# A change to a kernel

A Trainium2 kernel in raw Bass. Each change is traced through the code before it is run; then its result is given, and at the end why.

## The inputs

From the reference program:

~~~python
kernel_name = 'mk_flamingo_gated_d4_seqx_r8_1e69f1'
~~~

The reference program's inputs, by name, type and shape:

~~~text
x: float32 [16, 128, 128]
ctx_1024: float32 [16, 128, 128]
mask_BxS2_if1: int32 [16, 128]
mask_BxSxS2_if1: int32 [16, 128, 128]
mask_BxS2_bk1: bool [16, 128]
g_xattn: float32 [4]
g_ffn: float32 [4]
L0_xattn_Wq: float32 [128, 128]
L0_xattn_bq: float32 [128]
L0_xattn_Wk: float32 [128, 128]
L0_xattn_bk: float32 [128]
L0_xattn_Wv: float32 [128, 128]
L0_xattn_bv: float32 [128]
L0_xattn_Wo: float32 [128, 128]
L0_xattn_bo: float32 [128]
L0_ffn_gate_w: float32 [128, 8]
L0_ffn_bias: float32 [8]
L0_ffn_up_w: float32 [8, 128, 512]
L0_ffn_up_b: float32 [8, 512]
L0_ffn_down_w: float32 [8, 512, 128]
L0_ffn_down_b: float32 [8, 128]
L0_ffn_sw_up: float32 [128, 512]
L0_ffn_sb_up: float32 [512]
L0_ffn_sw_down: float32 [512, 128]
L0_ffn_sb_down: float32 [128]
L1_xattn_Wq: float32 [128, 128]
L1_xattn_bq: float32 [128]
L1_xattn_Wk: float32 [128, 128]
L1_xattn_bk: float32 [128]
L1_xattn_Wv: float32 [128, 128]
L1_xattn_bv: float32 [128]
L1_xattn_Wo: float32 [128, 128]
L1_xattn_bo: float32 [128]
L1_ffn_ln_gamma: float32 [128]
L1_ffn_ln_beta: float32 [128]
L1_ffn_fc1_q: int32 [128, 512]
L1_ffn_fc1_scales: float32 [1, 512]
L1_ffn_fc1_bias: float32 [512]
L1_ffn_fc2_q: int32 [512, 128]
L1_ffn_fc2_scales: float32 [4, 128]
L1_ffn_fc2_bias: float32 [128]
L2_xattn_Wq: float32 [128, 128]
L2_xattn_Wk: float32 [128, 128]
L2_xattn_Wv: float32 [128, 128]
L2_xattn_Wo: float32 [128, 128]
L2_ffn_w_gate: float32 [384, 128]
L2_ffn_w_up: float32 [384, 128]
L2_ffn_w_down: float32 [128, 384]
L3_xattn_Wq: float32 [128, 128]
L3_xattn_Wk: float32 [128, 128]
L3_xattn_Wv: float32 [128, 128]
L3_xattn_Wo: float32 [128, 128]
L3_ffn_rhs: float32 [128, 128]
~~~

## The kernel

This version passes the check below. Parts that the changes do not touch are left out, as marked.

~~~python
from contextlib import ExitStack
import numpy as np
import concourse.bass as bass
from concourse import mybir
F32 = mybir.dt.float32
F16 = mybir.dt.float16
I32 = mybir.dt.int32
U8 = mybir.dt.uint8
ACT = mybir.ActivationFunctionType
ALU = mybir.AluOpType
AX = mybir.AxisListType
ABSMAX = bass.bass_isa.ReduceOp.absmax
P = 128
NB = 16
NL = 4
NH = 16
DK = 8
NC = 4
CT = 512
BC = NB // NC
NG = 4
NE = 9
NI = 4
BIG = 32768.0
MASK_ROW, MAX_ROW = 3, 7
ROUND = 12582912.0
EPS = 1e-5
R_GATES, R_GBIAS, R_PRIO, R_BV, R_BO = 0, 8, 16, 24, 536
R_B2, R_S2, R_N = 1048, 1176, 1688
# ... lines 30 to 39 stand in the diff
    return UNITS * L, NB * L, NC * L
class SelfOrder:
    def __init__(self, engine, sem):
        self.engine, self.sem, self.n, self.base = engine, sem, 0, 0
    def __call__(self, ins):
        self.n += 1
        ins.then_inc(self.sem, 1)
        self.engine.wait_ge(self.sem, self.base + self.n)
# ... lines 48 to 53 left out
def flamingo(nc, a, out):
    with ExitStack() as ctx:
        def sb(name, shape, dt=F32):
            return ctx.enter_context(nc.sbuf_tensor(name, shape, dt))
        def sem(name):
            return ctx.enter_context(nc.semaphore(name))
        def sems(name, n=NL):
            return [sem(f"{name}{i}") for i in range(n)]
        bank = [ctx.enter_context(nc.psum_tensor(f"bank{i}", [P, CT], F32)) for i in range(8)]
        X = sb("X", [P, NB, P])
        XN = sb("XN", [P, NB, P])
        XT = sb("XT", [P, 2, NB, P], F16)
        XTH, XTL = XT[:, 0], XT[:, 1]
        XT32 = XT[:].rearrange("p s b t -> p (s b t)").bitcast(F32)
        CTH = sb("CTH", [P, NB, P], F16)
        CTL = sb("CTL", [P, NB, P], F16)
# ... lines 70 to 76 stand in the diff
        COLS = sb("COLS", [P, C_N])
        DB = sb("DB", [NE, P])
# ... lines 79 to 85 stand in the diff
        ID = sb("ID", [P, P])
        IDH = sb("IDH", [P, P], F16)
        IDB = sb("IDB", [P, P], F16)
        MV = sb("MV", [P, NB, 2])
        ST6 = sb("ST6", [P, NB, 6])
        RSTD = sb("RSTD", [P, NB])
# ... lines 92 to 97 stand in the diff
        AMR = sb("AMR", [P, A_N])
        SC = sb("SC", [P, A_N])
        DS = sb("DS", [P, A_N])
        SMALL = sb("SMALL", [P, 320])
        GWH = sb("GWH", [P, 8], F16)
        GWL = sb("GWL", [P, 8], F16)
# ... lines 104 to 107 left out
        DK_ = sb("DK_", [P, 8])
        HS = sb("HS", [P, 2, NE])
        EXPERTS = sb("EXPERTS", [P, NE, NI + 1])
        EXPERT = sb("EXPERT", [P, 2, NI + 1])
        TG = sb("TG", [P, 8])
# ... lines 113 to 115 left out
        MKH = sb("MKH", [NB, 2, P], F16)
# ... lines 117 to 120 left out
        def region(at, n, dt=F32):
            v = REGION[:, at:at + n]
            return v if dt == F32 else v.bitcast(dt)
        UPH = region(0, 2304, F16).rearrange("p (e i) -> p e i", e=NE)
        UPL = region(2304, 2304, F16).rearrange("p (e i) -> p e i", e=NE)
        DNH = region(4608, 2304, F16).rearrange("p (e i) -> p e i", e=NE)
        DNL = region(6912, 2304, F16).rearrange("p (e i) -> p e i", e=NE)
        G = region(9216, 4096).rearrange("p (s i t) -> p s i t", s=2, i=NI)
        GH = region(13312, 2048, F16).rearrange("p (s i t) -> p s i t", s=2, i=NI)
        GL = region(15360, 2048, F16).rearrange("p (s i t) -> p s i t", s=2, i=NI)
        ACC = region(17408, 2048).rearrange("p (b h) -> p b h", b=NB)
        W9T = region(9216, 1024)
        UPRAW = region(9216, 4608).rearrange("p (e i) -> p e i", e=NE)
        DNRAW = region(13824, 4608).rearrange("p (e i) -> p e i", e=NE)
# ... lines 135 to 142 stand in the diff
        RQ = region(128, 128)
        RQH = region(256, 64, F16)
        RQT = region(320, 64, F16)
        RSG = region(384, 128)
# ... lines 147 to 153 stand in the diff
        qscr = nc.dram_tensor("qscr", (NC, P, NG * CT), F16, kind="Internal").ap()
        mscr = nc.dram_tensor("mscr", (2, NC, CT), F16, kind="Internal").ap()
        ld_w, ld_ctx, ld_x, ld_small, ld_wo, ld_moe, ld_l2 = (
            sem(n) for n in ("ld_w", "ld_ctx", "ld_x", "ld_small", "ld_wo", "ld_moe", "ld_l2"))
        ld_mask, ld_fc, ld_rhs = sem("ld_mask"), sem("ld_fc"), sem("ld_rhs")
        scr_init, mask_put, mask_rows = sem("scr_init"), sem("mask_put"), sem("mask_rows")
        ident = sem("ident")
        am_local, am_all, scales = sem("am_local"), sem("am_all"), sem("scales")
        tanh_done = sem("tanh_done")
        ctx_hi, ctx_lo, w_hi, w_lo = sem("ctx_hi"), sem("ctx_lo"), sem("w_hi"), sem("w_lo")
        moe_hi, moe_lo = sem("moe_hi"), sem("moe_lo")
        mask_ready = sem("mask_ready")
        l2_deq, l2_tr, l2_cp = sem("l2_deq"), sem("l2_tr"), sem("l2_cp")
        kp_mm, kp_sum, kp_lo = sem("kp_mm"), sem("kp_sum"), sem("kp_lo")
        kp_put = sems("kp_put", 2)
        v_mm, v_out, v_ones = sem("v_mm"), sem("v_out"), sem("v_ones")
        xn_ready, xt_mm, xt_hi, xt_lo = (sems(n, 9) for n in ("xn_ready", "xt_mm", "xt_hi", "xt_lo"))
        q_mm, q_sum, q_lo, q_put = sem("q_mm"), sem("q_sum"), sem("q_lo"), sem("q_put")
        stack_in, max_in = sems("stack_in", 4), sems("max_in", 2)
# ... lines 173 to 179 stand in the diff
            sem(n) for n in ("gl_mm", "sig_done", "w9_ready", "w9t_mm", "w9t_cp", "bias_mm", "acc_init"))
        lg_ready, gh_done, l2_norm = sem("lg_ready"), sem("gh_done"), sem("l2_norm")
        up_mm, gelu_done, split_done, dn_mm, comb_done = (
            sem(n) for n in ("up_mm", "gelu_done", "split_done", "dn_mm", "comb_done"))
        moe_done = sem("moe_done")
        fc_ready, h_sum, f1_mm, silu_done, f2_mm, f2_out = (
            sem(n) for n in ("fc_ready", "h_sum", "f1_mm", "silu_done", "f2_mm", "f2_out"))
        gm_part, gm_all = sem("gm_part"), sem("gm_all")
        gu_mm, gu_cp, gq_done, gate_r, sig2, o_q, d_mm, d_out = (
            sem(n) for n in ("gu_mm", "gu_cp", "gq_done", "gate_r", "sig2", "o_q", "d_mm", "d_out"))
        r_q, r_mm, r_cp, z_mm, z_out, stored = (
            sem(n) for n in ("r_q", "r_mm", "r_cp", "z_mm", "z_out", "stored"))
        expert_cp = sem("expert_cp")
        dve_self, pool_self = sem("dve_self"), sem("pool_self")
        block = ctx.enter_context(nc.Block())
        @block.sync
        def _(sp):
            sp.dma_start(WRAW, a["watt"]).then_inc(ld_w, 16)
            sp.dma_start(CRAW, a["ctx_t"]).then_inc(ld_ctx, 16)
# ... lines 199 to 201 left out
            sp.dma_start(X[:], a["x"]).then_inc(ld_x, 16)
# ... lines 203 to 206 left out
            sp.dma_start(WO[:], a["wo"]).then_inc(ld_wo, 16)
            def put_parts(scr, chunk, slot, parts, done):
                dst = scr[chunk].rearrange("(m r) (g t) -> r m g t", r=4, g=NG)
                for row, part in enumerate(parts):
                    sp.dma_start(dst[row], part[:, slot, :]).then_inc(done, 16)
# ... lines 212 to 218 left out
            for L in range(NL):
                units0, batches0, chunks0 = earlier(L)
# ... lines 221 to 229 left out
                def load(c, i):
                    cols = slice(P * i, P * (i + 1))
                    for side, src in enumerate((kscr[L * NC + c], qscr[c])):
                        sp.dma_start(STK[:, side, i, :].rearrange("p (g t) -> p g t", g=NG),
                                     src.rearrange("p (g t) -> p g t", g=NG)[:, :, cols]
                                     ).then_inc(stack_in[i], 16)
                def put_max(b, i):
                    sp.wait_ge(nm_lo, batches0 + b + 1)
                    for part in range(2):
                        dst = STK[MAX_ROW + 4 * part:P:32, 1, i % 4, :].rearrange("p (g t) -> p g t", g=NG)
                        sp.dma_start(dst, NHL[:, i % 2, part, :]).then_inc(max_in[i % 2], 16)
# ... lines 241 to 243 left out
                with sp.Fori(0, NC - 1) as c:
                    for i in range(BC):
                        put_max(4 * c + (i + 1), i + 1)
                        sp.wait_ge(st_done, units0 + 16 * c + 4 * (i + 1))
# ... lines 248 to 256 left out
        def _(pool):
            order = SelfOrder(pool, pool_self)
            for scr, name, n in ((qscr, "q_const", 4 * NC), (kscr, "k_const", 4 * NL * NC)):
                dst = scr.rearrange("c (j i r) t -> r (c j) i t", j=4, r=4)[3]
                pool.dma_start(dst, a[name].rearrange("(o r) t -> o r t", o=1).to_broadcast((n, DK, NG * CT))
# ... lines 262 to 264 left out
            order(pool.memset(ID[:], 0.0))
            order(pool.affine_select(out=ID[:], in_=ID[:], compare_op=ALU.not_equal, fill=1.0, base=0,
                                     pattern=[[-1, P]], channel_multiplier=1))
            pool.tensor_copy(IDH[:], ID[:]).then_inc(ident, 1)
            pool.tensor_scalar(IDB[:], ID[:], BIG, 1.0, ALU.mult, ALU.mult).then_inc(ident, 1)
# ... lines 270 to 275 stand in the diff
            pool.wait_ge(mask_ready, 2)
            pool.wait_ge(scr_init, 32)
            pool.dma_start(mscr.rearrange("i c (b t) -> (c b) i t", b=BC), MKH[:]).then_inc(mask_put, 16)
            pool.wait_ge(mask_put, 16)
            for i, L in enumerate((1, 3)):
                for c in range(NC):
                    dst = kscr[L * NC + c].rearrange("(j r) (g t) -> r j g t", r=32, g=NG)[MASK_ROW]
                    src = mscr[i:i + 1, c:c + 1, :].to_broadcast((4, NG, CT))
                    pool.dma_start(dst, src).then_inc(mask_rows, 16)
            def residual_bias(L):
                pool.wait_ge(xn_ready[2 * L], NB)
                gbo = SMALL[:, 192:320]
                order(pool.tensor_scalar(gbo, ROWS[:, R_BO + P * L:R_BO + P * (L + 1)], TG[:, L:L + 1], 1.0,
                                         ALU.mult, ALU.mult))
                pool.tensor_tensor(X[:], X[:], gbo.rearrange("p (o d) -> p o d", o=1).to_broadcast((P, NB, P)),
# ... lines 291 to 295 left out
            pool.dma_start(FC2I, a["fc2_q"]).then_inc(ld_fc, 16)
            pool.dma_start(MRAW, a["mask2"]).then_inc(ld_fc, 16)
            residual_bias(1)
            pool.wait_ge(ld_fc, 48)
            pool.tensor_scalar(FC1[:], FC1I, -128.0, None, ALU.add).then_inc(fc_ready, 1)
# ... lines 301 to 307 stand in the diff
                pool.partition_all_reduce(SCAL[:, 8 + i:9 + i], SCAL[:, i:i + 1], P, ABSMAX).then_inc(gm_all, 1)
        @block.tensor
        def _(pe):
            def product3(dst, wh, wl, xh, xl, start=True, stop=True):
                pe.matmul(dst, wh, xh, start=start, stop=False)
                pe.matmul(dst, wh, xl, start=False, stop=False)
                return pe.matmul(dst, wl, xh, start=False, stop=stop)
            def norm_transposes(i, src, stage=6):
                for c in range(NC):
# ... lines 317 to 319 left out
                    for b in range(BC):
                        mm = pe.transpose(bank[stage + c % 2][:, P * b:P * (b + 1)], src[:, BC * c + b, :], ID[:])
                    mm.then_inc(xt_mm[i], 1)
            pe.wait_ge(ident, 2)
            pe.wait_ge(l2_deq, 1)
            for m in range(9):
                if m >= 8:
                    pe.wait_ge(l2_cp, 1)
                mm = pe.transpose(bank[6 + m // 4 % 2][:, P * (m % 4):P * (m % 4 + 1)],
                                  L2Q[:, P * m:P * (m + 1)], ID[:])
                if m % 4 == 3 or m == 8:
                    mm.then_inc(l2_tr, 1)
            pe.wait_ge(w_lo, 9)
            pe.wait_ge(ctx_lo, NC)
            def keys(c):
                for L in range(NL):
                    if live(0, 4 * c + (L - 2), 99):
# ... lines 337 to 340 left out
            with pe.Fori(1, NC) as c:
                keys(c)
            def some_values(it):
                for u in range(2):
                    if live(1, it, 99):
                        pe.wait_ge(v_out, 2 * it + (u - 1))
                    b = 2 * it + u
# ... lines 348 to 350 left out
            with pe.Fori(1, NB // 2) as it:
                some_values(it)
            def attention(L):
                units0, batches0, chunks0 = earlier(L)
                norm_transposes(2 * L, XN)
                for c in range(NC):
                    pe.wait_ge(xt_lo[2 * L], c + 1)
                    if c >= 2:
                        pe.wait_ge(q_sum, chunks0 + c - 1)
# ... lines 360 to 371 stand in the diff
                        cols = slice(P * g, P * (g + 1))
                        if L == 2:
                            pe.matmul(dst[:, cols], IDB[:], MB[:, b, :], start=True, stop=False)
# ... lines 375 to 386 stand in the diff
                        cols = slice(P * g, P * (g + 1))
                        if L == 2:
                            pe.matmul(dst[:, cols], MB[:, b, :], IDB[:], start=True, stop=False)
# ... lines 390 to 438 stand in the diff
                pe.wait_ge(xt_lo[1], NC)
                for b in range(NB):
                    mm = product3(bank[0][:, 8 * b:8 * b + 8], XTH[:, b, :], XTL[:, b, :], GWH[:], GWL[:])
                mm.then_inc(gl_mm, 1)
                pe.wait_ge(w9_ready, 1)
                for c in range(NC):
                    if c >= 2:
                        pe.wait_ge(w9t_cp, c - 1)
                    for b in range(BC):
                        mm = pe.transpose(bank[6 + c % 2][0:NE, P * b:P * (b + 1)], W9[:, BC * c + b, :], ID[:])
                    mm.then_inc(w9t_mm, 1)
# ... lines 450 to 452 left out
                    for b in range(BC):
                        mm = pe.matmul(bank[4 + c % 2][:, P * b:P * (b + 1)],
                                       W9T[0:NE, CT * (c % 2) + P * b:CT * (c % 2) + P * (b + 1)], DB[:],
                                       start=True, stop=True)
                    mm.then_inc(bias_mm, 1)
                def up(e, n, c):
                    for i in range(NI):
                        if live(1, n, 99):
# ... lines 461 to 464 left out
                def down(e, n, c):
# ... lines 466 to 470 left out
                    for t in range(BC):
                        tok = slice(P * t, P * (t + 1))
                        for i in range(NI):
                            w = slice(P * i, P * (i + 1))
                            mm = product3(bank[4 + s][:, tok], GH[:, s, i, tok], GL[:, s, i, tok],
                                          DNH[:, e, w], DNL[:, e, w], start=i == 0, stop=i == NI - 1)
                    mm.then_inc(dn_mm, 1)
# ... lines 478 to 504 left out
            def second(c):
# ... lines 506 to 508 left out
                for t in range(BC):
                    for i in range(NI):
                        mm = pe.matmul(bank[4 + c % 2][:, P * t:P * (t + 1)], G[:, c % 2, i, P * t:P * (t + 1)],
                                       FC2[:, i, :], start=i == 0, stop=i == NI - 1)
                mm.then_inc(f2_mm, 1)
            def fixed_point_mlp():
# ... lines 515 to 525 left out
                for b in range(NB):
                    if b >= 2:
                        pe.wait_ge(d_out, b - 1)
                    for i in range(3):
                        mm = pe.matmul(bank[4 + b % 2][:, 0:P], GT[:, i, P * b:P * (b + 1)], WL2T[:, 6 + i, :],
                                       start=i == 0, stop=i == 2)
                    mm.then_inc(d_mm, 1)
            def int8_product():
                pe.wait_ge(r_q, 1)
                pe.transpose(bank[0][:].bitcast(F16)[:, 0:P], RQH, IDH[:]).then_inc(r_mm, 1)
                pe.matmul(bank[1][:, 0:P], SCAL[:, 20:21].to_broadcast((P, P)), ID[:], start=True, stop=True
                          ).then_inc(r_mm, 1)
                for c in range(NC):
# ... lines 539 to 541 left out
                    for b in range(BC):
                        mm = pe.transpose(bank[6 + c % 2][:].bitcast(F16)[:, P * b:P * (b + 1)], XQH[:, BC * c + b, :], IDH[:])
                    mm.then_inc(xt_mm[7], 1)
# ... lines 545 to 559 left out
        def _(act):
            act.wait_ge(scales, 1)
            for c in range(NC):
                act.activation(CTH[:, BC * c:BC * (c + 1), :].rearrange("p b t -> p (b t)"), CRAW[:, CT * c:CT * (c + 1)],
                               ACT.Identity, scale=SC[:, A_CTX:A_CTX + 1]).then_inc(ctx_hi, 1)
            for m in range(9):
                mats = slice(m, m + 1) if m < 8 else slice(8, 12)
                act.activation(WAH[:, mats, :], WRAW[:, mats, :], ACT.Identity, scale=SC[:, m:m + 1]).then_inc(w_hi, 1)
            act.wait_ge(ld_small, 48)
            act.activation(TG[:], ROWS[:, R_GATES:R_GATES + 8], ACT.Tanh).then_inc(tanh_done, 1)
            for i in range(3):
# ... lines 571 to 573 left out
                act.copy(WL2T[:, m:m + n, :].rearrange("p m o -> p (m o)"), bank[6 + i % 2][:, 0:P * n]).then_inc(l2_cp, 1)
            def key_sums(c):
                for L in range(NL):
                    act.wait_ge(kp_mm, 4 * c + (L + 1))
                    if live(0, 4 * c + (L - 2), 99):
                        act.wait_ge(kp_lo, 4 * c + (L - 1))
                    act.activation(PJ[:, L % 2, :], bank[L % 2][:], ACT.Identity, bias=COLS[:, C_BK + L:C_BK + L + 1],
                                   scale=DK_[:, L:L + 1]).then_inc(kp_sum, 1)
            key_sums(0)
            with act.Fori(1, NC) as c:
                key_sums(c)
            act.wait_ge(scales, 2)
            act.activation(GWH[:], COLS[:, C_GW:C_GW + 8], ACT.Identity, scale=SC[:, A_GW:A_GW + 1]).then_inc(moe_hi, 1)
            for e in range(NE):
                act.activation(UPH[:, e, :], UPRAW[:, e, :], ACT.Identity, scale=SC[:, A_UP + e:A_UP + e + 1]
                               ).then_inc(moe_hi, 1)
                act.activation(DNH[:, e, :], DNRAW[:, e, :], ACT.Identity, scale=SC[:, A_DN + e:A_DN + e + 1]
                               ).then_inc(moe_hi, 1)
            def norm_hi(i):
                for c in range(NC):
                    act.wait_ge(xt_mm[i], c + 1)
                    act.copy(XTH[:, BC * c:BC * (c + 1), :].rearrange("p b t -> p (b t)"), bank[6 + c % 2][:]
                             ).then_inc(xt_hi[i], 1)
            def attention(L):
                units0, batches0, chunks0 = earlier(L)
                norm_hi(2 * L)
                for c in range(NC):
                    act.wait_ge(q_mm, chunks0 + c + 1)
                    if c >= 2:
# ... lines 603 to 638 stand in the diff
                act.activation(SIG[:], LG[:], ACT.Sigmoid).then_inc(sig_done, 1)
                for c in range(NC):
                    act.wait_ge(w9t_mm, c + 1)
                    if c >= 2:
                        act.wait_ge(bias_mm, c - 1)
                    act.copy(W9T[0:NE, CT * (c % 2):CT * (c % 2 + 1)], bank[6 + c % 2][0:NE, :]).then_inc(w9t_cp, 1)
                def turn(e, n0, slot):
                    act.copy(EXPERT[:, slot, :], EXPERTS[:, e, :]).then_inc(expert_cp, 1)
                    act.wait_ge(expert_cp, e + 1)
                    for c in range(NC):
                        n = n0 + c
                        for i in range(NI):
                            act.wait_ge(up_mm, n * 4 + (i + 1))
                            if live(2, n, 99):
                                act.wait_ge(split_done, n * 4 + (i - 7))
                            act.activation(G[:, c % 2, i, :], bank[i][:], ACT.Gelu, bias=EXPERT[:, slot, i:i + 1],
                                           scale=EXPERT[:, slot, NI:NI + 1]).then_inc(gelu_done, 1)
                turn(0, 0, 0)
                with act.Fori(0, NE // 2) as pair:
                    for slot in (1, 0):
                        e = 2 * pair + (2 - slot)
                        turn(e, e * 4, slot)
            def quantised_mlp():
                for c in range(NC):
# ... lines 663 to 665 left out
                    act.activation(H32[:, c % 2, :], bank[6 + c % 2][:], ACT.Identity, bias=COLS[:, C_BETA:C_BETA + 1],
                                   scale=COLS[:, C_GAMMA:C_GAMMA + 1]).then_inc(h_sum, 1)
                for c in range(NC):
                    for i in range(NI):
# ... lines 670 to 672 left out
                        act.activation(G[:, c % 2, i, :], bank[i][:], ACT.Silu, bias=COLS[:, C_B1 + i:C_B1 + i + 1],
                                       scale=COLS[:, C_S1 + i:C_S1 + i + 1]).then_inc(silu_done, 1)
            def fixed_point_mlp():
                for c in range(NC):
                    act.wait_ge(xt_mm[5], c + 1)
                    act.copy(XT32[:, CT * c:CT * (c + 1)], bank[6 + c % 2][:]).then_inc(xt_lo[5], 1)
                for m in range(6):
                    dst = GT if m < 3 else UT
                    for c in range(NC):
                        n = 4 * m + c
                        act.wait_ge(gu_mm, n + 1)
                        act.copy(dst[:, m % 3, CT * c:CT * (c + 1)], bank[n % 4][:]).then_inc(gu_cp, 1)
# ... lines 685 to 687 left out
            def int8_product():
                act.wait_ge(r_mm, 1)
                act.copy(RQT, bank[0][:].bitcast(F16)[:, 0:P]).then_inc(r_cp, 1)
# ... lines 691 to 703 left out
        def _(dve):
# ... lines 705 to 712 left out
            def low(dst, src, scale, hi):
                return dve.scalar_tensor_tensor(out=dst, in0=src, scalar=scale, in1=hi, op0=ALU.mult, op1=ALU.subtract)
# ... lines 715 to 720 left out
            dve.tensor_reduce(AM[:, A_CTX:A_CTX + 1], CRAW, AX.X, ALU.max, apply_absolute_value=True).then_inc(am_local, 1)
# ... lines 722 to 729 left out
            for m in range(9):
                mats = slice(m, m + 1) if m < 8 else slice(8, 12)
                dve.wait_ge(w_hi, m + 1)
                low(flat(WAL[:, mats, :]), flat(WRAW[:, mats, :]), SC[:, m:m + 1], flat(WAH[:, mats, :])).then_inc(w_lo, 1)
            dve.wait_ge(ld_mask, 32)
            dve.tensor_scalar(MKH[:, 0, :], MKI[:], 0.0, -BIG, ALU.is_equal, ALU.mult).then_inc(mask_ready, 1)
            dve.tensor_scalar(MKH[:, 1, :], MK8, 0.0, -BIG, ALU.is_equal, ALU.mult).then_inc(mask_ready, 1)
# ... lines 737 to 765 left out
            with dve.Fori(0, NB // 2) as it:
                for u in range(2):
                    dve.wait_ge(v_mm, 2 * it + (u + 1))
# ... lines 769 to 791 left out
            low(GWL[:], COLS[:, C_GW:C_GW + 8], SC[:, A_GW:A_GW + 1], GWH[:]).then_inc(moe_lo, 1)
            for e in range(NE):
                dve.wait_ge(moe_hi, 2 * e + 3)
                low(UPL[:, e, :], UPRAW[:, e, :], SC[:, A_UP + e:A_UP + e + 1], UPH[:, e, :]).then_inc(moe_lo, 1)
                low(DNL[:, e, :], DNRAW[:, e, :], SC[:, A_DN + e:A_DN + e + 1], DNH[:, e, :]).then_inc(moe_lo, 1)
            def stats(src, mv, batches):
# ... lines 798 to 800 left out
                for b in batches:
                    ins = dve.bn_aggr(mv[:, b, :], ST6[:, b, :])
                return ins
            def inverse_root(mv):
# ... lines 805 to 807 left out
                order(dve.tensor_scalar(y.bitcast(I32), y.bitcast(I32), -1.0, float(0x5F3759DF), ALU.mult, ALU.add))
# ... lines 809 to 812 left out
            def normalise(dst, src, mv, ready):
                for b in range(NB):
                    dve.tensor_scalar(dst[:, b, :], src[:, b, :], mv[:, b, 0:1], RSTD[:, b:b + 1],
# ... lines 816 to 819 left out
                    dve.tensor_tensor(flat(XTL[:, BC * c:BC * (c + 1), :]), bank[6 + c % 2][:],
                                      flat(XTH[:, BC * c:BC * (c + 1), :]), ALU.subtract).then_inc(xt_lo[i], 1)
            def attention(L):
                units0, batches0, chunks0 = earlier(L)
                inverse_root(MV)
# ... lines 825 to 831 stand in the diff
                norm_lo(2 * L)
                for c in range(NC):
                    s = c % 2
                    dve.wait_ge(q_sum, chunks0 + c + 1)
                    if c >= 2:
                        dve.wait_ge(q_put, 48 * chunks0 + 48 * (c - 1))
                    order(dve.tensor_copy(PJH[:, s, :], PJ[:, s, :]))
# ... lines 839 to 894 stand in the diff
                normalise(XN, X, MV, xn_ready[1])
                norm_lo(1)
                def each(ap, n=8):
                    return ap.rearrange("p (b o) -> p b o", o=1).to_broadcast((P, NB, n))
# ... lines 899 to 901 left out
                prio = ROWS[:, R_PRIO:R_PRIO + 8].rearrange("p (o e) -> p o e", o=1).to_broadcast((P, NB, 8))
                bias = ROWS[:, R_GBIAS:R_GBIAS + 8].rearrange("p (o e) -> p o e", o=1).to_broadcast((P, NB, 8))
# ... lines 904 to 910 left out
                for _ in range(2):
                    order(dve.tensor_reduce(m, lg, AX.X, ALU.max))
                    order(dve.tensor_tensor(key, lg, each(m), ALU.is_equal))
                    order(dve.tensor_tensor(key, key, prio, ALU.mult))
                    order(dve.tensor_reduce(m, key, AX.X, ALU.max))
                    order(dve.tensor_tensor(key, key, each(m), ALU.is_equal))
# ... lines 917 to 1010 left out
            def fixed_point_mlp():
                part = [0]
                def global_max(pieces):
# ... lines 1014 to 1016 left out
                    dve.tensor_reduce(SCAL[:, i:i + 1], SCAL[:, 16:16 + len(pieces)], AX.X, ALU.max).then_inc(gm_part, 1)
# ... lines 1018 to 1035 left out
                dve.tensor_reduce(SCAL[:, 1:2], SCAL[:, 16:19], AX.X, ALU.max).then_inc(gm_part, 1)
# ... lines 1037 to 1043 left out
                dve.tensor_reduce(SCAL[:, 2:3], SCAL[:, 16:19], AX.X, ALU.max).then_inc(gm_part, 1)
# ... lines 1045 to 1073 left out
            def int8_product():
# ... lines 1075 to 1094 left out
                dve.tensor_scalar(RSG, bank[1][:, 0:P], TG[:, 7:8], None, ALU.mult).then_inc(r_cp, 1)
                dve.wait_ge(r_cp, 2)
                for b in range(NB):
# ... lines 1098 to 1100 left out
                    dve.tensor_tensor(X[:, b, :], X[:, b, :], ON[:, b % 2, :], ALU.add).then_inc(z_out, 1)
            for put in kp_put:
                dve.wait_ge(put, 48 * NC * 2)
            dve.wait_ge(ld_x, 16)
# ... lines 1105 to 1114 left out
def _laid_out(x):
# ... lines 1116 to 1119 left out
    def w(L, name):
        v = np.asarray(x[f"L{L}_xattn_W{name}"])
        return v.T if t[L] else v
    def b(L, name):
        return np.asarray(x[f"L{L}_xattn_b{name}"]) if L < 2 else np.zeros(P, f)
    def row(*parts):
        return np.concatenate([np.asarray(p).reshape(-1) for p in parts]).reshape(1, -1)
    qk = [w(L, n)[:, perm] for n in "qk" for L in range(NL)]
    v = [w(L, "v") for L in range(NL)]
    up = np.concatenate([x["L0_ffn_up_w"], x["L0_ffn_sw_up"][None]])
    dn = np.concatenate([x["L0_ffn_down_w"], x["L0_ffn_sw_down"][None]])
    ub = np.concatenate([x["L0_ffn_up_b"], x["L0_ffn_sb_up"][None]])
    cols = ([b(L, "q")[perm] for L in range(NL)] + [b(L, "k")[perm] for L in range(NL)]
            + list(ub.reshape(NE * NI, P)) + list(x["L1_ffn_fc1_scales"].reshape(NI, P))
            + list(x["L1_ffn_fc1_bias"].reshape(NI, P)) + [x["L1_ffn_ln_gamma"], x["L1_ffn_ln_beta"]]
            + list(np.asarray(x["L0_ffn_gate_w"]).T))
    const = {side: np.zeros((DK, NG * CT), np.float16) for side in "qk"}
    const["q"][0] = BIG
    const["k"][1:3] = BIG
    return {
        "watt": np.stack(qk + v, 1),
        "ctx_t": x["ctx_1024"].transpose(2, 0, 1).reshape(P, NB * P),
        "x": x["x"].transpose(1, 0, 2),
        "cols": np.stack(cols, 1),
        "rows": row(x["g_xattn"], x["g_ffn"], x["L0_ffn_bias"], np.arange(8, 0, -1, dtype=f),
                    *[b(L, "v") for L in range(NL)], *[b(L, "o") for L in range(NL)],
                    x["L1_ffn_fc2_bias"], x["L1_ffn_fc2_scales"]),
        "down_b": np.concatenate([x["L0_ffn_down_b"], x["L0_ffn_sb_down"][None]]),
        "up_w": up.transpose(1, 0, 2),
# ... lines 1149 to 1155 stand in the diff
        "mask1": x["mask_BxS2_if1"],
        "mask2": x["mask_BxSxS2_if1"].transpose(1, 0, 2),
        "mask3": np.asarray(x["mask_BxS2_bk1"]).view(np.int32),
        "q_const": const["q"],
        "k_const": const["k"],
    }
def kernel(**inputs):
# ... lines 1163 to 1165 left out
    arrays = {k: np.ascontiguousarray(v) for k, v in _laid_out({k: np.asarray(v) for k, v in inputs.items()}).items()}
# ... lines 1167 to 1172 left out
~~~

## The check

Each version is built for the chip and then run in the instruction-level simulator with its race detector on. The run must end, and the outputs must be finite and agree with the reference within bounds. A version can fail by a data race, a semaphore race, a deadlock, NaN or inf, wrong values, a read of memory that it has not written, or a refusal by the build. The simulator fills memory that was never written with NaN and refuses most reads of bytes that still belong to an earlier tile.

## Change 1, to the kernel above

~~~diff
--- before.py
+++ after.py
@@ -30,10 +30,14 @@
 C_BQ, C_BK, C_UB, C_S1, C_B1, C_GAMMA, C_BETA, C_GW, C_N = 0, 4, 8, 44, 48, 52, 53, 54, 62
 A_Q, A_K, A_V, A_CTX, A_UP, A_DN, A_GW, A_UB, A_N = 0, 4, 8, 9, 10, 19, 28, 29, 38
 UNITS = NB * 4
+VA_N = NB * NL * NH * (DK + 1)
 ST_LAG, PV_LAG = 9, 10
 NT_LAG, L_LAG = 5, 6
-REC_LAG, ON_LAG, OT_LAG, Y_LAG, STAT_LAG = 13, 14, 16, 18, 19
+OC_LAG, T_LAG, REC_LAG, ON_LAG, OT_LAG, Y_LAG, STAT_LAG = 13, 15, 15, 16, 18, 19, 20
 STEPS = 4 * (NB - 1) + STAT_LAG + 1
+def due(n, lag):
+    b, off = divmod(n - lag, 4)
+    return b if off == 0 and 0 <= b < NB else None
 def live(lo, v, hi):
     return lo <= v < hi if isinstance(v, int) else True
 def earlier(L):
@@ -70,7 +74,8 @@
         WAH = sb("WAH", [P, 12, P], F16)
         WAL = sb("WAL", [P, 12, P], F16)
         WO = sb("WO", [P, NL, P])
-        VA = sb("VA", [P, NB, NL * NH, DK + 1])
+        VAF = sb("VAF", [P, VA_N + 32])
+        VA = VAF[:, 0:VA_N].rearrange("p (b h d) -> p b h d", b=NB, h=NL * NH)
         STK = sb("STK", [P, 2, 4, CT], F16)
         PR = sb("PR", [P, 4, CT])
         ROWS = sb("ROWS", [P, R_N])
@@ -79,7 +84,6 @@
         PJ = sb("PJ", [P, 2, CT])
         PJH = sb("PJH", [P, 2, CT], F16)
         PJL = sb("PJL", [P, 2, CT], F16)
-        MB = sb("MB", [P, NB, P], F16)
         FC1 = sb("FC1", [P, CT], F16)
         FC2 = sb("FC2", [P, NI, P])
         WL2T = sb("WL2T", [P, 9, P])
@@ -92,6 +96,7 @@
         NM = sb("NM", [P, 2, NH])
         NHL = sb("NHL", [NH, 2, 2, P], F16)
         REC = sb("REC", [P, 2, NH])
+        OC = sb("OC", [P, 2, CT])
         ON = sb("ON", [P, 2, P])
         OT = sb("OT", [P, 2, P])
         AM = sb("AM", [P, A_N])
@@ -135,8 +140,9 @@
         FC1I = region(0, 512, I32)
         FC2I = region(512, 512, I32)
         MRAW = region(1024, 2048, I32).rearrange("p (b k) -> p b k", b=NB)
-        XN2 = region(17408, 2048).rearrange("p (b h) -> p b h", b=NB)
+        XN2 = region(4096, 2048).rearrange("p (b h) -> p b h", b=NB)
         H32 = region(3072, 1024).rearrange("p (s t) -> p s t", s=2)
+        MB = region(18432, 1024, F16).rearrange("p (b k) -> p b k", b=NB)
         GT = region(0, 6144).rearrange("p (o t) -> p o t", o=3)
         UT = region(6144, 6144).rearrange("p (o t) -> p o t", o=3)
         TT = region(12288, 6144).rearrange("p (o t) -> p o t", o=3)
@@ -147,7 +153,7 @@
         XQH = region(1024, 1024, F16).rearrange("p (b h) -> p b h", b=NB)
         XQT = region(2048, 1024, F16).rearrange("p (b h) -> p b h", b=NB)
         WRAW = PR[:].rearrange("p s t -> p (s t)")[:, 0:12 * P].rearrange("p (m o) -> p m o", m=12)
-        CRAW = VA[:].rearrange("p b h d -> p (b h d)")[:, 0:NB * P]
+        CRAW = VAF[:, 0:NB * P]
         L2RAW = STK[:].rearrange("p a s t -> p (a s t)").bitcast(F32)[:, 0:9 * P]
         L2Q = PR[:].rearrange("p s t -> p (s t)")[:, 0:9 * P]
         kscr = nc.dram_tensor("kscr", (NL * NC, P, NG * CT), F16, kind="Internal").ap()
@@ -173,7 +179,8 @@
         s_done, max_done, nt_done, nm_hi, nm_lo = (
             sem(n) for n in ("s_done", "max_done", "nt_done", "nm_hi", "nm_lo"))
         st_done, exp_done, pv_done = sem("st_done"), sem("exp_done"), sem("pv_done")
-        rec_done, on_done, ot_done, ot_cp = (sem(n) for n in ("rec_done", "on_done", "ot_done", "ot_cp"))
+        oc_cp, t_mm, rec_done, on_done, ot_done, ot_cp = (
+            sem(n) for n in ("oc_cp", "t_mm", "rec_done", "on_done", "ot_done", "ot_cp"))
         y_done, x_done, xb_done, st6_done, mv_done = (
             sem(n) for n in ("y_done", "x_done", "xb_done", "st6_done", "mv_done"))
         gl_mm, sig_done, w9_ready, w9t_mm, w9t_cp, bias_mm, acc_init = (
@@ -270,6 +277,7 @@
             pool.wait_ge(am_local, 1)
             pool.partition_all_reduce(AMR[:, 0:A_UP], AM[:, 0:A_UP], P, ABSMAX).then_inc(am_all, 1)
             pool.wait_ge(ctx_lo, NC)
+            order(pool.memset(VAF[:, VA_N:], 0.0))
             pool.memset(VA[:, :, :, DK:DK + 1], 1.0).then_inc(v_ones, 1)
             pool.wait_ge(am_local, 2)
             pool.partition_all_reduce(AMR[:, A_UP:], AM[:, A_UP:], P, ABSMAX).then_inc(am_all, 1)
@@ -301,7 +309,7 @@
             order(pool.tensor_scalar(FC2[:].rearrange("p i o -> p (i o)"), FC2I, -128.0, None, ALU.add))
             order(pool.tensor_tensor(FC2[:].rearrange("p i o -> p (i o)"), FC2[:].rearrange("p i o -> p (i o)"),
                                      ROWS[:, R_S2:R_S2 + CT], ALU.mult))
-            order(pool.tensor_scalar(MB[:], MRAW, 0.0, -BIG, ALU.is_equal, ALU.mult))
+            order(pool.tensor_scalar(MB, MRAW, 0.0, -BIG, ALU.is_equal, ALU.mult))
             pool.memset(SCAL[:, 31:32], 0.0).then_inc(fc_ready, 1)
             for i in range(5):
                 pool.wait_ge(gm_part, i + 1)
@@ -360,12 +368,13 @@
                     product3(bank[4 + c % 2][:], WAH[:, L, :], WAL[:, L, :],
                              XTH[:, BC * c:BC * (c + 1), :], XTL[:, BC * c:BC * (c + 1), :]).then_inc(q_mm, 1)
                 pe.wait_ge(q_sum, chunks0 + NC)
-                def scores(n, k, b):
-                    j, slot = k % 4, k // 4 % 4
-                    dst = bank[k % 2]
+                def scores(n):
+                    b, j = divmod(n, 4)
+                    slot = b % 4
+                    dst = bank[n % 2]
                     if j == 0:
-                        pe.wait_ge(stack_in[slot], 8 * batches0 + (b - slot) * 8 + 32)
-                    if live(2, n, UNITS):
+                        pe.wait_ge(stack_in[slot], 8 * batches0 + 32 * (b // 4 + 1))
+                    if n >= 2:
                         pe.wait_ge(max_done, units0 + n - 1)
                     rows = slice(32 * j, 32 * (j + 1))
                     for g in range(NG):
@@ -375,12 +384,13 @@
                         mm = pe.matmul(dst[:, cols], STK[rows, 1, slot, cols], STK[rows, 0, slot, cols],
                                        start=L != 2, stop=True)
                     mm.then_inc(s_done, 1)
-                def shifted(n, k, b):
-                    j, slot = k % 4, k // 4 % 4
-                    dst = bank[2 + k % 2]
+                def shifted(n):
+                    b, j = divmod(n, 4)
+                    slot = b % 4
+                    dst = bank[2 + n % 2]
                     if j == 0:
-                        pe.wait_ge(max_in[slot % 2], 16 * batches0 + (b - slot % 2) * 16 + 32)
-                    if live(2, n, UNITS):
+                        pe.wait_ge(max_in[b % 2], 16 * batches0 + 32 * (b // 2 + 1))
+                    if n >= 2:
                         pe.wait_ge(exp_done, units0 + n - 1)
                     rows = slice(32 * j, 32 * (j + 1))
                     for g in range(NG):
@@ -390,49 +400,49 @@
                         mm = pe.matmul(dst[:, cols], STK[rows, 0, slot, cols], STK[rows, 1, slot, cols],
                                        start=L != 2, stop=True)
                     mm.then_inc(st_done, 1)
-                def values(n, k, b):
-                    j = k % 4
-                    o = bank[4 + k // 4 % 2]
+                def values(n):
+                    b, j = divmod(n, 4)
                     pe.wait_ge(exp_done, units0 + n + 1)
-                    if j == 0 and live(2, b, NB):
-                        pe.wait_ge(on_done, batches0 + b - 1)
+                    if j == 0 and b >= 2:
+                        pe.wait_ge(oc_cp, batches0 + b - 1)
                     for g in range(NG):
-                        h = NG * g + j
-                        mm = pe.matmul(o[:, (DK + 1) * h:(DK + 1) * (h + 1)], PR[:, j, P * g:P * (g + 1)],
-                                       VA[:, b, L * NH + h, :], start=True, stop=True)
+                        at = ((b * NL + L) * NH + NG * g + j) * (DK + 1)
+                        mm = pe.matmul(bank[4 + b % 2][32 * g:32 * (g + 1), P * j:P * (j + 1)],
+                                       VAF[:, at:at + 32], PR[:, j, P * g:P * (g + 1)], start=True, stop=True)
                     mm.then_inc(pv_done, 1)
-                def step(k, n0, b0):
-                    n = n0 + k
-                    if live(0, n, UNITS):
-                        scores(n, k, b0 + k // 4)
-                    b = b0 + (k - NT_LAG) // 4
-                    if (k - NT_LAG) % 4 == 0 and live(0, b, NB):
+                for n in range(STEPS):
+                    b = due(n, OT_LAG)
+                    if b is not None:
+                        pe.wait_ge(on_done, batches0 + b + 1)
+                        pe.wait_ge(nm_lo, batches0 + min(b + 4, NB))
+                        if b >= 1:
+                            pe.wait_ge(x_done, batches0 + b)
+                        pe.transpose(bank[7][:, P:2 * P], ON[:, b % 2, :], ID[:]).then_inc(ot_done, 1)
+                    if n < UNITS:
+                        scores(n)
+                    if 0 <= n - ST_LAG < UNITS:
+                        shifted(n - ST_LAG)
+                    if 0 <= n - PV_LAG < UNITS:
+                        values(n - PV_LAG)
+                    b = due(n, T_LAG)
+                    if b is not None:
+                        pe.wait_ge(oc_cp, batches0 + b + 1)
+                        if b >= 1:
+                            pe.wait_ge(on_done, batches0 + b)
+                        for j in range(4):
+                            mm = pe.transpose(bank[6][:, P * j:P * (j + 1)], OC[:, b % 2, P * j:P * (j + 1)], ID[:])
+                        mm.then_inc(t_mm, 1)
+                    b = due(n, NT_LAG)
+                    if b is not None:
                         pe.wait_ge(max_done, units0 + b * 4 + 4)
-                        if live(1, b, NB):
-                            pe.wait_ge(nm_lo, batches0 + b)
-                        pe.transpose(bank[6][0:NH, 0:P], NM[:, (k - NT_LAG) // 4 % 2, :], ID[:]).then_inc(nt_done, 1)
-                    if live(0, n - ST_LAG, UNITS):
-                        shifted(n - ST_LAG, k - ST_LAG, b0 + (k - ST_LAG) // 4)
-                    if live(0, n - PV_LAG, UNITS):
-                        values(n - PV_LAG, k - PV_LAG, b0 + (k - PV_LAG) // 4)
-                    b = b0 + (k - OT_LAG) // 4
-                    if (k - OT_LAG) % 4 == 0 and live(0, b, NB):
-                        pe.wait_ge(on_done, batches0 + b + 1)
-                        if live(1, b, NB):
-                            pe.wait_ge(x_done, batches0 + b)
-                        pe.transpose(bank[7][:, 0:P], ON[:, (k - OT_LAG) // 4 % 2, :], ID[:]).then_inc(ot_done, 1)
-                    b = b0 + (k - Y_LAG) // 4
-                    if (k - Y_LAG) % 4 == 0 and live(0, b, NB):
+                        if b >= 4:
+                            pe.wait_ge(x_done, batches0 + b - 3)
+                        pe.transpose(bank[7][0:NH, 0:P], NM[:, b % 2, :], ID[:]).then_inc(nt_done, 1)
+                    b = due(n, Y_LAG)
+                    if b is not None:
                         pe.wait_ge(ot_cp, batches0 + b + 1)
-                        pe.matmul(bank[7][:, 0:P], OT[:, (k - Y_LAG) // 4 % 2, :], WO[:, L, :], start=True, stop=True
+                        pe.matmul(bank[7][:, 2 * P:3 * P], OT[:, b % 2, :], WO[:, L, :], start=True, stop=True
                                   ).then_inc(y_done, 1)
-                for n in range(32):
-                    step(n % 16, n - n % 16, (n - n % 16) // 4)
-                with pe.Fori(2, 4) as it:
-                    for k in range(16):
-                        step(k, it * 16, it * 4)
-                for n in range(16 * 4, STEPS):
-                    step(n % 16, n - n % 16, (n - n % 16) // 4)
             def experts():
                 norm_transposes(1, XN)
                 pe.wait_ge(moe_lo, 2 * NE + 1)
@@ -603,36 +613,33 @@
                         act.wait_ge(q_lo, chunks0 + c - 1)
                     act.activation(PJ[:, c % 2, :], bank[4 + c % 2][:], ACT.Identity, bias=COLS[:, C_BQ + L:C_BQ + L + 1],
                                    scale=DS[:, A_Q + L:A_Q + L + 1]).then_inc(q_sum, 1)
-                def step(k, n0, b0):
-                    n = n0 + k
-                    b = b0 + (k - L_LAG) // 4
-                    if (k - L_LAG) % 4 == 0 and live(0, b, NB):
-                        i = (k - L_LAG) // 4 % 2
+                for n in range(STEPS):
+                    b = due(n, L_LAG)
+                    if b is not None:
                         act.wait_ge(nt_done, batches0 + b + 1)
-                        if live(2, b, NB):
-                            act.wait_ge(max_in[i], 16 * batches0 + (b - i) * 16)
-                        act.activation(NHL[:, i, 0, :], bank[6][0:NH, 0:P], ACT.Copy, scale=1.0 / BIG
+                        if b >= 2:
+                            act.wait_ge(max_in[b % 2], 16 * batches0 + 32 * (b // 2))
+                        act.activation(NHL[:, b % 2, 0, :], bank[7][0:NH, 0:P], ACT.Copy, scale=1.0 / BIG
                                        ).then_inc(nm_hi, 1)
+                    b = due(n, OT_LAG)
+                    if b is not None:
+                        act.wait_ge(ot_done, batches0 + b + 1)
+                        if b >= 2:
+                            act.wait_ge(y_done, batches0 + b - 1)
+                        act.copy(OT[:, b % 2, :], bank[7][:, P:2 * P]).then_inc(ot_cp, 1)
                     m = n - ST_LAG
-                    if live(0, m, UNITS):
+                    if 0 <= m < UNITS:
                         act.wait_ge(st_done, units0 + m + 1)
-                        if live(4, m, UNITS):
+                        if m >= 4:
                             act.wait_ge(pv_done, units0 + m - 3)
-                        act.activation(PR[:, (k - ST_LAG) % 4, :], bank[2 + (k - ST_LAG) % 2][:], ACT.Exp,
-                                       scale=float(DK) ** -0.5).then_inc(exp_done, 1)
-                    b = b0 + (k - OT_LAG) // 4
-                    if (k - OT_LAG) % 4 == 0 and live(0, b, NB):
-                        act.wait_ge(ot_done, batches0 + b + 1)
-                        if live(2, b, NB):
-                            act.wait_ge(y_done, batches0 + b - 1)
-                        act.copy(OT[:, (k - OT_LAG) // 4 % 2, :], bank[7][:, 0:P]).then_inc(ot_cp, 1)
-                for n in range(32):
-                    step(n % 16, n - n % 16, (n - n % 16) // 4)
-                with act.Fori(2, 4) as it:
-                    for k in range(16):
-                        step(k, it * 16, it * 4)
-                for n in range(16 * 4, STEPS):
-                    step(n % 16, n - n % 16, (n - n % 16) // 4)
+                        act.activation(PR[:, m % 4, :], bank[2 + m % 2][:], ACT.Exp, scale=float(DK) ** -0.5
+                                       ).then_inc(exp_done, 1)
+                    b = due(n, OC_LAG)
+                    if b is not None:
+                        act.wait_ge(pv_done, units0 + b * 4 + 4)
+                        if b >= 2:
+                            act.wait_ge(t_mm, batches0 + b - 1)
+                        act.copy(OC[:, b % 2, :], bank[4 + b % 2][:]).then_inc(oc_cp, 1)
             def experts():
                 norm_hi(1)
                 act.wait_ge(lg_ready, 1)
@@ -825,7 +832,7 @@
                 if L == 2:
                     dve.wait_ge(fc_ready, 2)
                     keep = SMALL[:, 64:64 + NB]
-                    order(dve.tensor_reduce(keep, MB[:], AX.X, ALU.max))
+                    order(dve.tensor_reduce(keep, MB, AX.X, ALU.max))
                     order(dve.tensor_scalar(keep, keep, 0.0, None, ALU.is_equal))
                     order(dve.tensor_tensor(RSTD[:], RSTD[:], keep, ALU.mult))
                 normalise(XN, X, MV, xn_ready[2 * L])
@@ -839,56 +846,44 @@
                     dve.tensor_tensor(PJL[:, s, :], PJ[:, s, :], PJH[:, s, :], ALU.subtract).then_inc(q_lo, 1)
                 if L < 2:
                     dve.wait_ge(xb_done, L + 1)
-                def step(k, n0, b0):
-                    n = n0 + k
-                    b = b0 + (k - L_LAG) // 4
-                    if (k - L_LAG) % 4 == 0 and live(0, b, NB):
-                        i = (k - L_LAG) // 4 % 2
+                heads = bank[6][:].rearrange("p (h d) -> p h d", d=32)
+                for n in range(STEPS):
+                    b = due(n, L_LAG)
+                    if b is not None:
                         dve.wait_ge(nm_hi, batches0 + b + 1)
-                        low(NHL[:, i, 1, :], bank[6][0:NH, 0:P], 1.0 / BIG, NHL[:, i, 0, :]).then_inc(nm_lo, 1)
-                    b = b0 + (k - STAT_LAG) // 4
-                    if (k - STAT_LAG) % 4 == 0 and live(0, b, NB):
+                        low(NHL[:, b % 2, 1, :], bank[7][0:NH, 0:P], 1.0 / BIG, NHL[:, b % 2, 0, :]).then_inc(nm_lo, 1)
+                    b = due(n, STAT_LAG)
+                    if b is not None:
                         dve.wait_ge(x_done, batches0 + b + 1)
-                        dve.wait_ge(ld_x, 16)
                         dve.bn_stats(ST6[:, b, :], X[:, b, :]).then_inc(st6_done, 1)
-                    if live(0, n, UNITS):
-                        j, par = k % 4, k // 4 % 2
+                    if n < UNITS:
+                        b, j = divmod(n, 4)
                         dve.wait_ge(s_done, units0 + n + 1)
-                        if j == 0 and live(2, b0 + k // 4, NB):
-                            dve.wait_ge(nt_done, batches0 + b0 + (k // 4 - 1))
-                        dve.tensor_reduce(NM[:, par, 4 * j:4 * j + 4], bank[k % 2][:].rearrange("p (g t) -> p g t", g=NG),
+                        if j == 0 and b >= 2:
+                            dve.wait_ge(nt_done, batches0 + b - 1)
+                        dve.tensor_reduce(NM[:, b % 2, 4 * j:4 * j + 4], bank[n % 2][:].rearrange("p (g t) -> p g t", g=NG),
                                           AX.X, ALU.max, negate=True).then_inc(max_done, 1)
-                    b = b0 + (k - REC_LAG) // 4
-                    if (k - REC_LAG) % 4 == 0 and live(0, b, NB):
-                        i = (k - REC_LAG) // 4 % 2
-                        o = bank[4 + i][:, 0:NH * (DK + 1)].rearrange("p (h d) -> p h d", d=DK + 1)
-                        dve.wait_ge(pv_done, units0 + b * 4 + 4)
-                        dve.reciprocal(REC[:, i, :], o[:, :, DK]).then_inc(rec_done, 1)
-                    b = b0 + (k - ON_LAG) // 4
-                    if (k - ON_LAG) % 4 == 0 and live(0, b, NB):
-                        i = (k - ON_LAG) // 4 % 2
-                        o = bank[4 + i][:, 0:NH * (DK + 1)].rearrange("p (h d) -> p h d", d=DK + 1)
+                    b = due(n, STAT_LAG)
+                    if b is not None:
+                        dve.wait_ge(st6_done, batches0 + b + 1)
+                        dve.bn_aggr(MV[:, b, :], ST6[:, b, :]).then_inc(mv_done, 1)
+                    b = due(n, REC_LAG)
+                    if b is not None:
+                        dve.wait_ge(t_mm, batches0 + b + 1)
+                        dve.reciprocal(REC[:, b % 2, :], heads[:, :, DK]).then_inc(rec_done, 1)
+                    b = due(n, ON_LAG)
+                    if b is not None:
                         dve.wait_ge(rec_done, batches0 + b + 1)
-                        if live(2, b, NB):
+                        if b >= 2:
                             dve.wait_ge(ot_done, batches0 + b - 1)
-                        dve.tensor_tensor(ON[:, i, :].rearrange("p (h d) -> p h d", d=DK), o[:, :, 0:DK],
-                                          REC[:, i, :].rearrange("p (h o) -> p h o", o=1).to_broadcast((P, NH, DK)),
+                        dve.tensor_tensor(ON[:, b % 2, :].rearrange("p (h d) -> p h d", d=DK), heads[:, :, 0:DK],
+                                          REC[:, b % 2, :].rearrange("p (h o) -> p h o", o=1).to_broadcast((P, NH, DK)),
                                           ALU.mult).then_inc(on_done, 1)
-                    b = b0 + (k - Y_LAG) // 4
-                    if (k - Y_LAG) % 4 == 0 and live(0, b, NB):
+                    b = due(n, Y_LAG)
+                    if b is not None:
                         dve.wait_ge(y_done, batches0 + b + 1)
-                        dve.scalar_tensor_tensor(out=X[:, b, :], in0=bank[7][:, 0:P], scalar=TG[:, L:L + 1],
+                        dve.scalar_tensor_tensor(out=X[:, b, :], in0=bank[7][:, 2 * P:3 * P], scalar=TG[:, L:L + 1],
                                                  in1=X[:, b, :], op0=ALU.mult, op1=ALU.add).then_inc(x_done, 1)
-                for n in range(32):
-                    step(n % 16, n - n % 16, (n - n % 16) // 4)
-                with dve.Fori(2, 4) as it:
-                    for k in range(16):
-                        step(k, it * 16, it * 4)
-                for n in range(16 * 4, STEPS):
-                    step(n % 16, n - n % 16, (n - n % 16) // 4)
-                    b = n - 16 * 4
-                    dve.wait_ge(st6_done, batches0 + b + 1)
-                    dve.bn_aggr(MV[:, b, :], ST6[:, b, :]).then_inc(mv_done, 1)
                 dve.wait_ge(mv_done, batches0 + NB)
             def experts():
                 inverse_root(MV)
@@ -1149,7 +1144,7 @@
         "down_w": dn.reshape(NE, NI, P, P).transpose(2, 0, 1, 3).reshape(P, NE, CT),
         "w_l2": np.concatenate([np.asarray(x[f"L2_ffn_w_{n}"]).reshape(3, P, P).transpose(1, 0, 2).reshape(P, 3 * P)
                                 for n in ("gate", "up")] + [x["L2_ffn_w_down"]], 1),
-        "wo": np.stack([w(L, "o") for L in range(NL)], 1),
+        "wo": np.stack([w(L, "o").reshape(NG, 4, DK, P).transpose(1, 0, 2, 3).reshape(P, P) for L in range(NL)], 1),
         "rhs_t": x["L3_ffn_rhs"].T,
         "fc1_q": x["L1_ffn_fc1_q"],
         "fc2_q": x["L1_ffn_fc2_q"].reshape(NI, P, P).transpose(1, 0, 2).reshape(P, CT),
~~~

### Trace

1. Inventory in diff order.
 - Constants: `VA_N`, new lags, `due`.
 - `VA` becomes a view of `VAF` with 32 extra columns.
 - `MB` leaves its own tensor for region 18432..19456; `XN2` moves from 17408 to 4096; `OC` is added.
 - Semaphores `oc_cp` and `t_mm` are added.
 - Pool: a pad memset, and `MB` as a view.
 - PE: `scores`, `shifted` and `values` rewritten, with transposed values in banks 4/5, `OC` transposes in bank 6, and NT, OT and Y all in bank 7.
 - ACT: order of copies, plus the `OC` copy.
 - DVE: `heads` in bank 6, `bn_aggr` inside the loop, `ld_x` wait gone.
 - Host: `wo` rows permuted.

2. Space and bounds. `VA_N` = 16·4·16·9 = 9216. `MB` frees 4096 B, `OC` takes 2·512·4 = 4096 B, and the pad adds 128 B, so the growth is small. The largest `at` is 1023·9 = 9207, and 9207+32 = 9239 lies under 9248.

3. Does the 32-wide stationary read touch unwritten bytes? Nine columns belong to the head; 23 belong to following heads, layers or batches. DVE evacuates all values in its loop before `attention(0)`, and PE needs DVE's later `xn_ready`/`xt_lo` before it gets to `values`. The pad is zeroed by `order(pool.memset(VAF[:, VA_N:], 0.0))`, which finishes before the memset that increments `v_ones`. The line that waits on `v_ones` is left out; the pad has the same cover as the ones columns. The junk rows are finite, so they bring in no NaN.

4. Region aliases. `MB` 18432..19456 holds 1024 words = 2048 F16 = 16·128. It overlaps `ACC` (17408..19456). The pool write follows `residual_bias(1)`, which waits `xn_ready[2]` at 16, after DVE has finished experts. `GL` ends at 17408, `TT` and `DNRAW` at 18432. `XN2` 4096..6144 sits after `H32` (ends 4096) and below `G` (9216). It overlaps `UPL`/`DNH`, dead after experts, and `GT`, written by ACT only after `gu_mm`, in the next feed-forward. These are disjoint in time.

5. Head order. `values` puts head 4g+j at partitions 32g.., columns 128j... The transpose leaves it in bank 6 columns 128j+32g+d, so `heads` index 4j+g holds head 4g+j. `wo` reshaped (g, j, d) and transposed to (j, g, d) gives row group 4j+g the rows of head 4g+j. Example: g=1, j=2 is head 6, slot 9 on both sides. Column 8 of each group of 32 is the sum, which `heads[:, :, DK]` reads.

6. Legality of `values`. K = 128, M = 32, N = 128, output partitions 0/32/64/96. The Trainium skill's TensorE page permits a column tile at each of these starts. `start=True` clears bits over the bank for that quadrant (PSUM page), but each matmul is a complete group, so nothing accumulated is lost. All 512 columns and four quadrants are written before the `OC` copy.

7. Banks 4/5. `OC(b)` waits `pv_done` 4b+4. PE writes batch b+2 after `oc_cp` b+1. For b=0, `q_sum` chunks0+4 protects. `OC` slots: b=2 waits `t_mm` 1, so T(0) has read slot 0.

8. Bank 6. T(b) waits `oc_cp` b+1 and `on_done` b; DVE waits `t_mm` b+1. For b=0 the norm reads are covered by `xt_lo`. REC(b) comes after T(b), which comes after ON(b-1), so its slot is free.

9. Bank 7: can one engine read while PE writes another column range? PE order: NT(0)@5, NT(1)@9, NT(2)@13, NT(3)@17, OT(0)@18, Y(0)@19, NT(4)@21, OT(1)@22, and so on. NT(1) lacks an `nm_lo` wait. It waits `max_done` 8, whose last increment is DVE step 7. `low(0)` is on DVE step 6, ahead of it, and itself waited `nm_hi`, so both reads are finished; VectorE is strict FIFO. In general `low(b-1)` is step 4b+2 and the last reduction step 4b+3. That closes it.

10. OT(0)@18 follows NT(3); it waits `nm_lo` ≥ 4, so both reads of NT(3) are done. Y(0) waits `ot_cp` 1. NT(4)@21 waits `x_done` 1, so DVE's read of Y(0) is done. OT(1) waits `nm_lo` 5 and `x_done` 1. Middle b=8: OT waits `nm_lo` 12 and `x_done` 8. Last b=15: `min(19,16)` = 16, `x_done` 15. ACT's OT copy against DVE's `low`: PE held OT until `nm_lo`. No overlap remains.

11. Deadlock? OT(0) at the start of PE step 18 needs `low(3)` at DVE step 18. DVE through 17 needs `s_done` 18 (PE step 17), T(0) (PE 15) and ON at 16. ACT reaches L(3) after step 17: Exp m=8 needs shifted(8), PE step 17; OC(1) needs values(7), PE step 17, which needs Exp 7 on ACT step 16. All precede. NT(b)@4b+5 needs X(b-4) on DVE step 4b+3, which needs Y(b-4) and T(b-3), both PE step 4b+3. T(b) needs OC(b), ACT step 4b+13. Y(b) needs the OT copy, which ACT issues at step 4b+18. L(3) waits `max_in[1]` 32, put_max(1), which needs `low(1)`. No cycle.

12. Counts. `stack_in`: old (b-slot)·8+32, new 32(b//4+1): b=5 gives 64 both ways. `max_in`: b=5 gives 96 both ways; ACT's b=5 gives 64 both ways. Over a layer they reach 128 and 256, matching 8·16 and 16·16. `STEPS` = 81 includes STAT(15) at 80. `due` rejects negative batches. `mv_done` still gets 16 per layer, each after `st6_done` b+1.

13. Removed `ld_x` wait: DVE already normalises `X` before this loop, and PE and pool steps between depend on it. The stats lines are left out, but the first wait, `dve.wait_ge(ld_x, 16)`, is printed; nothing printed shows `X` unloaded here.

14. Weighing: no fault found. The riskiest access is the shared bank 7, closed by `pe.wait_ge(nm_lo, batches0 + min(b + 4, NB))` and the `x_done` waits, with NT(1..3) leaning on DVE order through `max_done`. The forecast is a pass, with left-out lines as the remaining doubt.

Verdict before the run: it passes the check (chance of passing: 86 in 100).

### Result

The version passed the check.

## Why change 1 passed

A near version deadlocked:

~~~text
DeadlockException: Deadlock detected!
simulate(): machine quiescent with 30 timeline(s) still parked — deadlock:
  core 0 I-10255: parked on SemWait { wait: SyncWait { sync_type: semaphore, id: 185, ant_name: Some("nm_hi"), wait_mode: sem_ge_imm, wait_value: Some(4), wait_reg: None }, receive_overhead_ns: 7 }
  core 0 I-1066: parked on SemWait { wait: SyncWait { sync_type: semaphore, id: 186, ant_name: Some("nm_lo"), wait_mode: sem_ge_imm, wait_value: Some(4), wait_reg: None }, receive_overhead_ns: 29 }
[cut]
~~~

From that version to this one:

~~~diff
--- before.py
+++ after.py
@@ -615,10 +615,4 @@
                                    scale=DS[:, A_Q + L:A_Q + L + 1]).then_inc(q_sum, 1)
                 for n in range(STEPS):
-                    b = due(n, OT_LAG)
-                    if b is not None:
-                        act.wait_ge(ot_done, batches0 + b + 1)
-                        if b >= 2:
-                            act.wait_ge(y_done, batches0 + b - 1)
-                        act.copy(OT[:, b % 2, :], bank[7][:, P:2 * P]).then_inc(ot_cp, 1)
                     b = due(n, L_LAG)
                     if b is not None:
@@ -628,4 +622,10 @@
                         act.activation(NHL[:, b % 2, 0, :], bank[7][0:NH, 0:P], ACT.Copy, scale=1.0 / BIG
                                        ).then_inc(nm_hi, 1)
+                    b = due(n, OT_LAG)
+                    if b is not None:
+                        act.wait_ge(ot_done, batches0 + b + 1)
+                        if b >= 2:
+                            act.wait_ge(y_done, batches0 + b - 1)
+                        act.copy(OT[:, b % 2, :], bank[7][:, P:2 * P]).then_inc(ot_cp, 1)
                     m = n - ST_LAG
                     if 0 <= m < UNITS:
~~~

The version holds because batch 3's maximum reaches ACT before batch 0's output does. At n = 18, `due(n, OT_LAG)` gives 0 and `due(n, L_LAG)` gives 3. PE withholds transpose OT(0) until `pe.wait_ge(nm_lo, batches0 + min(b + 4, NB))`, which is 4 in layer 0, since bank 7 also holds `NM`. DVE reaches `nm_lo` 4 only after `nm_hi` 4, which ACT's `NHL` activation raises. Here ACT issues that activation first. It needs `nt_done` 4, from PE step 17, and then waits for `ot_done`.

The near version put the `OT` block first. ACT waits for `ot_done` 1, PE for `nm_lo` 4, DVE for `nm_hi` 4, and that increment stands behind ACT's own wait: a cycle of three in-order engines. The message shows `nm_hi` at 4, which fits DVE's wait, and `nm_lo` at 4, which fits PE's wait; it does not name the engines. ACT's link is not in the uncut lines and follows from the code. Only the block order differs.

The deciding rule comes from the code: a wait blocks every later instruction on its engine, so the producer of `nm_hi` must precede the wait that depends on it.

Collisions in bank 7 are kept off by that same `nm_lo` wait, the `x_done` waits, the `ot_cp` wait before Y and, for NT(1) to NT(3), DVE's order behind `max_done`.

On a chip. No chip run of this version is shown, and a pass in the simulator leaves that open.

The trace in hindsight. The forecast was right. Step 11 decided it: it placed `low(3)` at DVE step 18 and L(3) on ACT after step 17. It also put the `OT` copy at ACT step 4b+18, which is 18 for batch 0, but it did not say that L(3) falls on that same step and stands ahead of the copy's `ot_done` wait, which is the order the near version reversed. Its "No cycle" was therefore true, with its most fragile link unstated. Steps 9 and 10 gave sound reasons for bank 7, with correct counts: `max_done` 8, `nm_lo` 4 and 5, `x_done` 1. Step 3 rested in part on a left-out line (the wait on `v_ones`); the pass settles that doubt for the simulator.

To carry over. When a change makes one engine's transpose wait for a later batch's semaphore because they share a PSUM bank, list the blocks of each engine that fall on the same step, and check that the producer of that semaphore, and every instruction it depends on through other waits (here ACT's `NHL` activation, through `nm_hi`), is issued before its own engine's wait for the transpose.
